# A change to a kernel

A Trainium2 kernel in raw Bass. Each change is traced through the code before it is run; then its result is given, and at the end why.

## The inputs

From the reference program:

~~~python
kernel_name = 'mk_adaln_attn_ffn_d1_seqx_r8_6bf23b'
~~~

The reference program's inputs, by name, type and shape:

~~~text
x: float32 [2, 512, 128]
cond_8: float32 [2, 8]
L0_cond_W_up: float32 [8, 256, 128]
L0_cond_b_up: float32 [8, 256]
L0_cond_W_gate: float32 [8, 256, 128]
L0_cond_b_gate: float32 [8, 256]
L0_cond_W_down: float32 [8, 128, 256]
L0_cond_b_down: float32 [8, 128]
L0_attn_Wq: float32 [128, 128]
L0_attn_bq: float32 [128]
L0_attn_Wk: float32 [128, 128]
L0_attn_bk: float32 [128]
L0_attn_Wv: float32 [128, 128]
L0_attn_bv: float32 [128]
L0_attn_Wo: float32 [128, 128]
L0_attn_bo: float32 [128]
L0_attn_conv_w: float32 [16, 16, 3]
L0_attn_conv_b: float32 [16]
L0_cond2_W_base: float32 [128, 128]
L0_cond2_b_base: float32 [128]
L0_cond2_As: float32 [8, 16, 128]
L0_cond2_Bs: float32 [8, 128, 16]
L0_ffn_wg: float32 [128, 8]
L0_ffn_w1: float32 [8, 128, 512]
L0_ffn_b1: float32 [8, 512]
L0_ffn_w2: float32 [8, 512, 128]
L0_ffn_b2: float32 [8, 128]
~~~

## The kernel

This version passes the check below. Parts that the changes do not touch are left out, as marked.

~~~python
import numpy as np
import concourse.bass as bass
from concourse import mybir
from contextlib import ExitStack
B, S, C = 2, 512, 128
H, DH, TAPS = 16, 8, 3
E, HE, HID = 8, 256, 512
T = B * S
NT = T // 128
QT = S // 128
G = 4
NG = H // G
U = G * QT
RING = 8
AHEAD = 4
TURN = 3
STAGES = 14
CAP = T // E
VW = 32
NJ = HID // 128
BQ, BK, BO, BB, CW = 0, 1, 2, 3, 4
CB = CW + H * TAPS
B1 = CB + H
WG = B1 + E * NJ
LW = WG + E
BV = LW + B
NCOLS = BV + C
WU, WGT, WD, EB = 0, HE, 2 * HE, 2 * HE + 2 * C
EW = EB + 5
ID, TRI, IO8, IP, IOTA = 0, 128, 256, 264, 272
NCONST = IOTA + E * CAP
def build(nc, cond, wexp, xT, wqkvo, lora, cols, b2row, w1, w2, consts, out):
    f32, f32r = mybir.dt.float32, mybir.dt.float32r
    u32 = mybir.dt.uint32
    ALU, ACT, AX = mybir.AluOpType, mybir.ActivationFunctionType, mybir.AxisListType
    with ExitStack() as ctx:
        def sb(name, shape, dt=f32):
            return ctx.enter_context(nc.sbuf_tensor(name, shape, dt))
        def sem(name):
            return ctx.enter_context(nc.semaphore(name))
        banks = [ctx.enter_context(nc.psum_tensor(n, [128, 512], f32))
                 for n in ("sc0", "sc1", "sc2", "sc3", "tp0", "tp1", "pvbank", "misc")]
        SC, TP, PV, MISC = banks[0:4], banks[4:6], banks[6], banks[7]
# ... lines 44 to 48 left out
        xTs = sb("xTs", [128, T])
# ... lines 50 to 52 left out
        weff = sb("weff", [128, B, 128])
        col = sb("col", [128, NCOLS])
# ... lines 55 to 57 left out
        cst = sb("cst", [128, NCONST])
        ones = sb("ones", [128, 128])
        ident, tri = cst[:, ID:ID + 128], cst[:, TRI:TRI + 128]
        RAW = sb("RAW", [128, NG, S])
        yT, q32 = RAW[:, 0:B, :], RAW[:, B, :]
        Qh = sb("Qh", [128, B, S], f32r)
        Ql = sb("Ql", [128, B, S], f32r)
        Kp = sb("Kp", [128, B, S + 2])
        V = sb("V", [128, B, QT, H, DH])
# ... lines 67 to 75 left out
        nbias = sb("nbias", [128, RING])
        Pb = sb("Pb", [128, RING, S])
        PT = sb("PT", [128, G, QT, S])
        rec = sb("rec", [128, NG, QT, G])
        O = sb("O", [128, QT, C])
        OT = sb("OT", [128, S])
        x1T = sb("x1T", [128, S])
        X1 = sb("X1", [128, NT, C])
        zT = sb("zT", [128, S])
        Zh = sb("Zh", [128, NT, C], f32r)
        Zl = sb("Zl", [128, NT, C], f32r)
        lg = sb("lg", [128, QT, E])
# ... lines 88 to 94 left out
        SR = sb("SR", [128, T])
        D = sb("D", [128, NT, T], f32r)
# ... lines 97 to 102 left out
        DT = flat[:, 0:1024]
        HT = [flat[:, 1024 + 512 * i:1536 + 512 * i].rearrange("p (j s) -> p j s", j=NJ) for i in range(2)]
        CT = flat[:, 2048:3072]
        OUT = flat[:, 3072:4096].rearrange("p (t m) -> p t m", t=NT)
# ... lines 107 to 115 left out
        def _(sp):
            sp.dma_start(condS[:, :], cond).then_inc(s["cond"], 16)
            sp.dma_start(xTs[:, :], xT).then_inc(s["xt"], 16)
            sp.wait_ge(s["cidx"], B)
            for b in range(B):
# ... lines 121 to 131 left out
        def _(pool):
            pool.memset(ones[:, :], 1.0).then_inc(s["ones"], 1)
            for b in range(B):
                pool.memset(Kp[:, b, 0:1], 0.0).then_inc(s["kpad"], 1)
                pool.memset(Kp[:, b, S + 1:S + 2], 0.0).then_inc(s["kpad"], 1)
            pool.memset(Vst[:, :, :, DH:DH + 1], 1.0).then_inc(s["vpad"], 1)
            pool.memset(Vst[:, :, :, DH + 1:VW], 0.0).then_inc(s["vpad"], 1)
            pool.wait_ge(s["cols"], 16)
            def fetch_taps(hd, o, n):
                src = col[:, CW + TAPS * o:CW + TAPS * (o + 1)] if isinstance(o, int) else \
                    col[:, bass.ds(CW + TAPS * o, TAPS)]
                pool.wait_ge(s["d"], hd)
                pool.tensor_copy(cwS[:, n, :], src).then_inc(s["cw"], 1)
            def low_half(hd, n):
                pool.wait_ge(s["cw"], hd + 3)
                pool.wait_ge(s["hi"], hd + 1)
                pool.tensor_tensor(Kl[:, n, :], kc[:, :], Kh[:, n, :].bitcast(f32), ALU.subtract)\
                    .then_inc(s["lo"], 1)
            def outer_taps(hd, b, n):
                pool.tensor_scalar(ta[:, :], Kp[:, b, 0:S], cwS[:, n, 0:1], 1.0, ALU.mult, ALU.mult)\
                    .then_inc(s["ac"], 1)
                pool.tensor_scalar(tc_[:, :], Kp[:, b, 2:S + 2], cwS[:, n, 2:3], 1.0, ALU.mult, ALU.mult)\
                    .then_inc(s["ac"], 1)
                pool.wait_ge(s["ac"], 2 * hd + 2)
                if not isinstance(hd, int) or hd >= 2:
                    pool.wait_ge(s["kc"], hd - 1)
                pool.tensor_tensor(td[:, n, :], ta[:, :], tc_[:, :], ALU.add).then_inc(s["d"], 1)
# ... lines 159 to 188 left out
        def _(act):
            act.dma_start(col[:, :], cols).then_inc(s["cols"], 16)
            act.dma_start(wq[:, :, :], wqkvo).then_inc(s["wq"], 16)
            act.dma_start(lo_w[:, :, :], lora).then_inc(s["lora"], 16)
            act.dma_start(cst[:, :], consts).then_inc(s["cst"], 16)
            def high_first(hd):
                act.wait_ge(s["kc"], hd + 1)
                act.activation(Kh[:, hd, :], kc[:, :], ACT.Copy).then_inc(s["hi"], 1)
# ... lines 197 to 199 left out
            for b in range(B):
# ... lines 201 to 212 left out
                act.wait_ge(s["qev"], b + 1)
                act.activation(Qh[:, b, :], q32[:, :], ACT.Copy).then_inc(s["qhi"], 1)
            high_first(1)
            def high_half(hd, n):
                act.wait_ge(s["kc"], hd + 1)
                act.wait_ge(s["sc"], QT * (hd - 1))
                act.activation(Kh[:, n, :], kc[:, :], ACT.Copy).then_inc(s["hi"], 1)
            def exp(n, k):
                act.wait_ge(s["mx"], n + 2)
                act.activation(Pb[:, k, :], Pb[:, k, :], ACT.Exp, bias=nbias[:, k:k + 1], scale=-1.0)\
                    .then_inc(s["ex"], 1)
            def stage_values(b, g):
                act.wait_ge(s["pv"], H * b + G * g + 1)
                src = V[:, b, :, bass.ds(G * g, G), :] if not isinstance(g, int) else \
                    V[:, b, :, G * g:G * g + G, :]
                act.activation(Vst[:, :, :, 0:DH], src, ACT.Copy).then_inc(s["vst"], 1)
            def after(b, k):
                tiles = slice(QT * b, QT * (b + 1))
                by_token = MISC[:, :].rearrange("p (t m) -> p t m", t=QT)
                if k == 4:
                    act.wait_ge(s["o2t"], b + 1)
                    act.activation(OT[:, :], MISC[:, :], ACT.Copy).then_inc(s["ote"], 1)
                elif k == 6:
                    act.wait_ge(s["xtr"], b + 1)
                    act.activation(X1[:, tiles, :], by_token, ACT.Copy).then_inc(s["xte"], 1)
                elif k == 8:
                    act.wait_ge(s["ztr"], b + 1)
                    act.activation(Zh[:, tiles, :], by_token, ACT.Copy).then_inc(s["zhi"], 1)
                elif k == 9:
                    act.wait_ge(s["nl"], b + 1)
                    act.activation(es[:, :, :], lg[:, :, :], ACT.Exp).then_inc(s["nla"], 1)
                elif k == 11:
                    act.wait_ge(s["srm"], b + 1)
                    act.activation(SR[:, S * b:S * (b + 1)], MISC[:, :], ACT.Copy).then_inc(s["sre"], 1)
            def unit(b, g, u):
                n = U * (NG * b + g) + u
                hd = H * b + G * g + u // QT
                if u % QT == 0 and (not isinstance(g, int) or hd + 2 < B * H):
                    high_half(hd + 2, (u // QT) % 2)
                if not isinstance(g, int) or n + AHEAD < U * NG * B:
                    exp(n + AHEAD, (u + AHEAD) % RING)
                if b == 1 and isinstance(g, int) and g == 0 and u >= 4:
                    after(0, u - 4)
                if u % 2 == 1:
                    act.wait_ge(s["tp"], n + 2)
                    act.activation(PT[:, u // QT % G, :, (u % QT) * 128:(u % QT + 1) * 128],
                                   TP[1][:, :].rearrange("p (k q) -> p k q", k=QT), ACT.Copy)\
                        .then_inc(s["eva"], 1)
                if u == 3:
                    stage_values(b, g)
            act.wait_ge(s["vev"], B)
            act.wait_ge(s["vpad"], 2)
            for k in range(AHEAD):
                exp(k, k)
            for u in range(TURN):
                unit(0, 0, u)
            with act.Fori(0, NG - 1) as g:
                for u in range(TURN, U + TURN):
                    unit(0, g, u)
            for u in range(TURN, U):
                unit(0, NG - 1, u)
            for u in range(U + TURN):
                unit(1, 0, u)
            with act.Fori(1, NG - 1) as g:
                for u in range(TURN, U + TURN):
                    unit(1, g, u)
            for u in range(TURN, U):
                unit(1, NG - 1, u)
            for k in range(STAGES):
# ... lines 282 to 284 left out
            for e in range(E):
                if e % 2 == 0:
# ... lines 287 to 289 left out
                    for j in range(NJ):
                        act.activation(HT[0][:, j, :], SC[2][:, j * 128:(j + 1) * 128], ACT.Relu,
                                       bias=col[:, B1 + NJ * e + j:B1 + NJ * e + j + 1]).then_inc(s["heva"], 1)
                act.wait_ge(s["eom"], e + 1)
                act.activation(EOh[:, e, :], TP[e % 2][:, 0:C], ACT.Copy).then_inc(s["eoh"], 1)
            act.wait_ge(s["cmb"], 1)
            act.activation(CT[:, 0:512], PV[:, :], ACT.Copy).then_inc(s["ctea"], 1)
        @block.vector
        def _(dve):
            dve.memset(nbias[:, 0:1], 0.0).then_inc(s["evd"], 1)
            dve.memset(nbias[:, 1:2], 0.0).then_inc(s["raw"], 1)
            dve.memset(nbias[:, 2:3], 0.0).then_inc(s["mx"], 1)
            dve.memset(spare[:, 0:2], 0.0).then_inc(s["spare"], 1)
            dve.wait_ge(s["cond"], 16)
            for b in range(B):
                dve.max(cmax[:, 8 * b:8 * b + 8], condS[:, E * b:E * b + E]).then_inc(s["cmax"], 1)
# ... lines 306 to 311 left out
            for b in range(B):
                dve.tensor_scalar(bs[:, b, :], lo_w[:, 1, :], col[:, LW + b:LW + b + 1], 2.0,
                                  ALU.mult, ALU.mult).then_inc(s["bsc"], 1)
            for b in range(B):
                dve.wait_ge(s[f"we{b}"], 16)
                dve.tensor_scalar(hb[:, b, :], we[:, b, EB:EB + 2], 0.5, None, ALU.mult).then_inc(s["hb"], 1)
            for b in range(B):
                dve.wait_ge(s["wefmm"], b + 1)
                dve.tensor_tensor(weff[:, b, :], MISC[:, 0:C], lo_w[:, 2, :], ALU.add).then_inc(s["wefe"], 1)
            def middle_tap(hd, b, o, n):
                at = CW + TAPS * o + 1
                w = col[:, at:at + 1] if isinstance(o, int) else col[:, bass.ds(at, 1)]
                dve.wait_ge(s["d"], hd + 1)
                dve.wait_ge(s["lo"], hd)
                dve.scalar_tensor_tensor(kc[:, :], Kp[:, b, 1:S + 1], w, td[:, n, :], ALU.mult, ALU.add)\
                    .then_inc(s["kc"], 1)
            for b in range(B):
# ... lines 329 to 334 left out
                for i in range(2):
                    dve.wait_ge(s["sm"], 2 * b + i + 1)
                    dve.wait_ge(s["mlp"], 4 * b + 3 + i)
                    dve.scalar_tensor_tensor(Hb[b][i], SC[2 + i][:, :], we[:, b, EB + 2 + i:EB + 3 + i],
                                             Sb_[b][i], ALU.add, ALU.mult).then_inc(s["hm"], 1)
                dve.wait_ge(s["ymm"], b + 1)
                dve.tensor_scalar(yT[:, b, :], TP[0][:, :], we[:, b, EB + 4:EB + 5], None, ALU.add)\
# ... lines 342 to 346 left out
                dve.tensor_scalar(q32[:, :], TP[1][:, :], col[:, BQ:BQ + 1], -float(DH) ** -0.5,
                                  ALU.add, ALU.mult).then_inc(s["qev"], 1)
                dve.wait_ge(s["vmm"], b + 1)
                bv = col[:, BV:BV + C].rearrange("p (h d) -> p h d", d=DH)
# ... lines 351 to 357 left out
            def maximum(n, k, o):
                cb = col[:, CB + o:CB + o + 1] if isinstance(o, int) else col[:, bass.ds(CB + o, 1)]
                dve.wait_ge(s["sc"], n + 1)
                dve.tensor_scalar(Pb[:, k, :], SC[k % 4][:, :], cb, None, ALU.subtract, ALU.min,
                                  accum_out=nbias[:, k:k + 1]).then_inc(s["mx"], 1)
            def raw_out(b, g):
                dve.wait_ge(s["pv"], H * b + G * g + G + 1)
                dst = RAW[:, g:g + 1, :] if isinstance(g, int) else RAW[:, bass.ds(g, 1), :]
                dve.tensor_copy(dst, PV[:, :].rearrange("p (a q) -> p a q", a=1)).then_inc(s["raw"], 1)
            def over_experts(a):
                return a.rearrange("p (t a) -> p t a", a=1).broadcast_to([128, QT, E])
            io8 = cst[:, IO8:IO8 + E].rearrange("p (a e) -> p a e", a=1).broadcast_to([128, QT, E])
            lmax, ssum, rs, gmax, idx, pos, keep, s1 = (r1[:, i, :] for i in range(8))
            def after(b, k):
                tiles = slice(QT * b, QT * (b + 1))
                n = [14 * b + (9 if k == 10 else 0)]
                def step(ins):
                    n[0] += 1
                    ins.then_inc(s["nr"], 1)
                    dve.wait_ge(s["nr"], n[0])
                if k < 4:
                    dve.wait_ge(s["otr"], NG * b + k + 1)
                    t = MISC[:, :].rearrange("p (j t w) -> p t j w", j=G, t=QT)
                    dve.reciprocal(rec[:, k, :, :], t[:, :, :, DH]).then_inc(s["rcp"], 1)
                    dve.wait_ge(s["rcp"], NG * b + k + 1)
                    r = rec[:, k, :, :].rearrange("p t (j a) -> p t j a", a=1)
                    dve.tensor_tensor(O[:, :, k * G * DH:(k + 1) * G * DH].rearrange("p t (j d) -> p t j d", d=DH),
                                      t[:, :, :, 0:DH], r.broadcast_to([128, QT, G, DH]), ALU.mult)\
                        .then_inc(s["on"], 1)
                elif k == 5:
                    dve.wait_ge(s["wo"], b + 1)
                    dve.scalar_tensor_tensor(x1T[:, :], MISC[:, :], col[:, BO:BO + 1], xTs[:, S * b:S * (b + 1)],
                                             ALU.add, ALU.add).then_inc(s["x1"], 1)
                elif k == 7:
                    dve.wait_ge(s["zmm"], b + 1)
                    dve.tensor_scalar(zT[:, :], MISC[:, :], col[:, BB:BB + 1], None, ALU.add).then_inc(s["zte"], 1)
                elif k == 8:
                    dve.wait_ge(s["zhi"], b + 1)
                    dve.tensor_tensor(Zl[:, tiles, :], MISC[:, :].rearrange("p (t m) -> p t m", t=QT),
                                      Zh[:, tiles, :].bitcast(f32), ALU.subtract).then_inc(s["zlo"], 1)
                elif k == 9:
                    L = MISC[:, 0:QT * E].rearrange("p (t e) -> p t e", e=E)
                    dve.wait_ge(s["lgm"], b + 1)
                    step(dve.tensor_reduce(lmax, L, AX.X, ALU.max))
                    dve.tensor_tensor(lg[:, :, :], L, over_experts(lmax), ALU.subtract).then_inc(s["nl"], 1)
                    dve.wait_ge(s["nla"], b + 1)
                    step(dve.tensor_reduce(ssum, es[:, :, :], AX.X, ALU.add))
# ... lines 405 to 409 left out
                    step(dve.tensor_reduce(idx, eq[:, :, :], AX.X, ALU.min))
                    step(dve.tensor_scalar(s1, idx, float(E), None, ALU.add))
                    dve.tensor_tensor(mask[:, tiles, :], io8, over_experts(s1), ALU.is_equal).then_inc(s["msk"], 1)
                elif k == 10:
                    dve.wait_ge(s["cum"], b + 1)
                    cum = MISC[:, 64:64 + QT * E].rearrange("p (t e) -> p t e", e=E)
                    step(dve.tensor_tensor(eq[:, :, :], cum, mask[:, tiles, :], ALU.mult))
                    step(dve.tensor_reduce(pos, eq[:, :, :], AX.X, ALU.add))
                    step(dve.tensor_scalar(keep, pos, float(CAP), None, ALU.is_le))
                    dve.tensor_tensor(gval[:, tiles], gmax, keep, ALU.mult).then_inc(s["rt"], 1)
                    step(dve.scalar_tensor_tensor(s1, idx, float(CAP), pos, ALU.mult, ALU.add))
                    step(dve.tensor_tensor(s1, s1, keep, ALU.mult))
                    dve.tensor_scalar(slot[:, tiles], s1, -1.0, None, ALU.add).then_inc(s["slt"], 1)
                    dve.wait_ge(s["slt"], b + 1)
                    for q in range(QT):
                        dve.tensor_scalar(diag[:, q, :], ident, slot[:, QT * b + q:QT * b + q + 1], None, ALU.mult)\
                            .then_inc(s["dg"], 1)
                elif k >= 11:
                    for t in {11: (0, 1), 12: (2,), 13: (3,)}.get(k, ()):
                        t += QT * b
                        dve.tensor_scalar(D[:, t, :], cst[:, IOTA:IOTA + T], slot[:, t:t + 1], None, ALU.is_equal)\
                            .then_inc(s["disp0"], 1)
            def unit(b, g, u):
                n = U * (NG * b + g) + u
                m, j = u + AHEAD, u // QT
                if not isinstance(g, int) or n + AHEAD < U * NG * B:
                    over = isinstance(g, int) and G * g + m // QT >= H
                    maximum(n + AHEAD, m % RING, G * g + m // QT - (H if over else 0))
                if b == 1 and isinstance(g, int) and g == 0 and u >= 4:
                    after(0, u - 4)
                if u % 2 == 0:
                    dve.wait_ge(s["tp"], n + 2)
                    dve.tensor_copy(PT[:, j % G, :, (u % QT) * 128:(u % QT + 1) * 128],
                                    TP[0][:, :].rearrange("p (k q) -> p k q", k=QT))\
                        .then_inc(s["evd"], 1)
                if u % QT == 2 and (not isinstance(g, int) or H * b + G * g + j + 3 < B * H):
                    over = isinstance(g, int) and G * g + j + 3 >= H
                    middle_tap(H * b + G * g + j + 3, b + 1 if over else b,
                               G * g + j + 3 - (H if over else 0), (j + 1) % 2)
                if u == U + 2:
                    if isinstance(g, int) and b:
                        dve.wait_ge(s["otr"], NG * b)
                    raw_out(b, g)
                elif u == 2 and b == 1:
                    raw_out(0, NG - 1)
            middle_tap(1, 0, 1, 1)
            for k in range(AHEAD):
                maximum(k, k, 0)
            middle_tap(2, 0, 2, 0)
            for u in range(TURN):
                unit(0, 0, u)
            with dve.Fori(0, NG - 1) as g:
                for u in range(TURN, U + TURN):
                    unit(0, g, u)
            for u in range(TURN, U):
                unit(0, NG - 1, u)
            dve.wait_ge(s["cst"], 16)
            for u in range(U + TURN):
                unit(1, 0, u)
            with dve.Fori(1, NG - 1) as g:
                for u in range(TURN, U + TURN):
                    unit(1, g, u)
            for u in range(TURN, U):
                unit(1, NG - 1, u)
            raw_out(1, NG - 1)
            for k in range(STAGES):
                after(1, k)
            dve.wait_ge(s["dsp"], 2)
            dve.tensor_copy(DT[:, 512:1024], SC[1][:, :]).then_inc(s["dted"], 1)
            dve.wait_ge(s["sre"], B)
            def spread(e):
                dve.tensor_scalar(D[:, e, :], SR[:, :], cst[:, IP + e:IP + e + 1], None, ALU.is_equal)\
                    .then_inc(s["dt2"], 1)
# ... lines 483 to 495 left out
            dve.wait_ge(s["cmb"], 2)
            dve.tensor_copy(CT[:, 512:1024], MISC[:, :]).then_inc(s["cted"], 1)
            for t in range(NT):
                dve.wait_ge(s["ftr"], t // QT + 1)
                bank = SC[t // QT]
                dve.scalar_tensor_tensor(OUT[:, t, :], bank[:, (t % QT) * 128:(t % QT + 1) * 128],
                                         gval[:, t:t + 1], X1[:, t, :], ALU.mult, ALU.add).then_inc(s["fo"], 1)
        @block.tensor
        def _(pe):
            pe.wait_ge(s["lora"], 16)
            for b in range(B):
                pe.wait_ge(s["bsc"], b + 1)
                if b:
                    pe.wait_ge(s["wefe"], b)
                pe.matmul(MISC[:, 0:C], lo_w[:, 0, :], bs[:, b, :], start=True, stop=True).then_inc(s["wefmm"], 1)
            pe.wait_ge(s["xt"], 16)
            pe.wait_ge(s["wq"], 16)
            for b in range(B):
# ... lines 514 to 525 left out
                for i in range(2):
                    pe.wait_ge(s["hm"], 2 * b + i + 1)
                    mm = pe.matmul(TP[0][:, :], we[:, b, WD + i * C:WD + (i + 1) * C], Hb[b][i],
                                   start=(i == 0), stop=(i == 1))
                mm.then_inc(s["ymm"], 1)
                pe.wait_ge(s["yev"], b + 1)
                if b:
                    pe.wait_ge(s["kev"], b)
                pe.matmul(PV[:, :], wq[:, 1, :], yT[:, b, :], start=True, stop=True).then_inc(s["kmm"], 1)
                if b:
                    pe.wait_ge(s["qev"], b)
                pe.matmul(TP[1][:, :], wq[:, 0, :], yT[:, b, :], start=True, stop=True).then_inc(s["qmm"], 1)
                if b == 0:
                    pe.wait_ge(s["wefe"], B)
                else:
                    pe.wait_ge(s["vev"], b)
                for k in range(QT):
                    mm = pe.matmul(MISC[:, k * 128:(k + 1) * 128], yT[:, b, k * 128:(k + 1) * 128], wq[:, 2, :],
                                   start=True, stop=True)
                mm.then_inc(s["vmm"], 1)
            def scores(n, hd, b, u):
                k, q = u % 4, u % QT
                qh, ql = Qh[:, b, q * 128:(q + 1) * 128], Ql[:, b, q * 128:(q + 1) * 128]
                h2 = (u // QT) % 2
                if q == 0:
                    pe.wait_ge(s["hi"], hd + 1)
                    pe.wait_ge(s["lo"], hd + 1)
                pe.wait_ge(s["mx"], n - 2)
                pe.matmul(SC[k][:, :], ql, Kh[:, h2, :], start=True, stop=False)
                pe.matmul(SC[k][:, :], qh, Kl[:, h2, :], start=False, stop=False)
                pe.matmul(SC[k][:, :], qh, Kh[:, h2, :], start=False, stop=True).then_inc(s["sc"], 1)
            def outputs(hd, j, gi):
                pe.wait_ge(s["evd"], 2 * hd + 3)
                pe.wait_ge(s["eva"], 2 * hd + 3)
                if j == 0:
                    pe.wait_ge(s["vst"], gi + 1)
                    pe.wait_ge(s["raw"], gi + 1)
                for k in range(QT):
                    for t in range(QT):
                        mm = pe.matmul(PV[32 * t:32 * t + VW, 128 * j:128 * (j + 1)], Vst[:, k, j, :],
                                       PT[:, j, k, 128 * t:128 * (t + 1)], start=(k == 0), stop=(k == QT - 1))
                mm.then_inc(s["pv"], 1)
            def after(b, k):
                def turn(src, name):
                    for q in range(QT):
                        mm = pe.transpose(MISC[:, q * 128:(q + 1) * 128], src(q), ident)
                    mm.then_inc(s[name], 1)
                if k < 4:
                    if k:
                        pe.wait_ge(s["on"], NG * b + k)
                    elif b:
                        pe.wait_ge(s["sre"], b)
                    pe.wait_ge(s["raw"], NG * (b + 1) + 1)
                    turn(lambda j: RAW[:, k, j * 128:(j + 1) * 128], "otr")
                elif k == 4:
                    pe.wait_ge(s["on"], NG * (b + 1))
                    turn(lambda q: O[:, q, :], "o2t")
                elif k == 5:
                    pe.wait_ge(s["ote"], b + 1)
                    pe.matmul(MISC[:, :], wq[:, 3, :], OT[:, :], start=True, stop=True).then_inc(s["wo"], 1)
                elif k == 6:
                    pe.wait_ge(s["x1"], b + 1)
                    turn(lambda q: x1T[:, q * 128:(q + 1) * 128], "xtr")
                elif k == 7:
                    pe.wait_ge(s["xte"], b + 1)
                    pe.matmul(MISC[:, :], weff[:, b, :], x1T[:, :], start=True, stop=True).then_inc(s["zmm"], 1)
                elif k == 8:
                    pe.wait_ge(s["zte"], b + 1)
                    turn(lambda q: zT[:, q * 128:(q + 1) * 128], "ztr")
                elif k == 9:
                    pe.wait_ge(s["zlo"], b + 1)
                    for q in range(QT):
                        mm = pe.matmul(MISC[:, q * E:(q + 1) * E], zT[:, q * 128:(q + 1) * 128],
                                       col[:, WG:WG + E], start=True, stop=True)
                    mm.then_inc(s["lgm"], 1)
                elif k == 10:
                    pe.wait_ge(s["msk"], b + 1)
                    for q in range(QT):
                        t = QT * b + q
                        for p in range(t + 1):
                            mm = pe.matmul(MISC[:, 64 + q * E:64 + (q + 1) * E], ones[:, :] if p < t else tri,
                                           mask[:, p, :], start=(p == 0), stop=(p == t))
                    mm.then_inc(s["cum"], 1)
                elif k == 11:
                    pe.wait_ge(s["dg"], QT * (b + 1))
                    pe.matmul(MISC[:, :], ones[:, :], diag, start=True, stop=True).then_inc(s["srm"], 1)
            def unit(b, g, u):
                gi = NG * b + g
                n, m = U * gi + u, u + AHEAD
                if not isinstance(g, int) or n + AHEAD < U * NG * B:
                    over = isinstance(g, int) and G * g + m // QT >= H
                    scores(n + AHEAD, H * b + G * g + m // QT, b + 1 if over else b, m)
                pe.wait_ge(s["ex"], n + 2)
                pe.wait_ge(s["evd" if u % 2 == 0 else "eva"], (U // 2) * gi + u // 2 + 1)
                for k in range(QT):
                    mm = pe.transpose(TP[u % 2][:, k * 128:(k + 1) * 128],
                                      Pb[:, u % RING, k * 128:(k + 1) * 128], ident)
                mm.then_inc(s["tp"], 1)
                if u % QT == 1 and not (isinstance(g, int) and b + g == 0 and u == 1):
                    outputs(H * b + G * g + u // QT - 1, (u // QT - 1) % G, gi - (1 if u == 1 else 0))
                if b == 1 and isinstance(g, int) and g == 0 and u >= 3:
                    after(0, u - 3)
            pe.wait_ge(s["cst"], 16)
            pe.wait_ge(s["ones"], 1)
            pe.wait_ge(s["hm"], 2 * B)
            pe.transpose(TP[0][:, 0:128], ones[:, :], ident).then_inc(s["tp"], 1)
            pe.transpose(TP[0][:, 128:256], ones[:, :], ident).then_inc(s["pv"], 1)
            for k in range(AHEAD):
                if k == 0:
                    pe.wait_ge(s["qhi"], B)
                    pe.wait_ge(s["qlo"], B)
# ... lines 637 to 641 left out
                pe.matmul(SC[k][:, :], qh, Kl[:, 0, :], start=False, stop=False)
                pe.matmul(SC[k][:, :], qh, Kh[:, 0, :], start=False, stop=True).then_inc(s["sc"], 1)
            for u in range(TURN):
                unit(0, 0, u)
            with pe.Fori(0, NG - 1) as g:
                for u in range(TURN, U + TURN):
                    unit(0, g, u)
            for u in range(TURN, U):
                unit(0, NG - 1, u)
            for u in range(U + TURN):
                unit(1, 0, u)
            with pe.Fori(1, NG - 1) as g:
                for u in range(TURN, U + TURN):
                    unit(1, g, u)
            for u in range(TURN, U):
                unit(1, NG - 1, u)
            outputs(B * H - 1, G - 1, B * NG - 1)
            for k in range(STAGES):
                after(1, k)
            for h in range(2):
                for t in range(NT):
# ... lines 663 to 666 left out
                    mm = pe.matmul(SC[h][:, :], Zh[:, t, :], D[:, t, 512 * h:512 * (h + 1)],
                                   start=False, stop=(t == NT - 1))
                mm.then_inc(s["dsp"], 1)
            def up(e):
                pe.wait_ge(s["dtea"], 1)
                pe.wait_ge(s["dted"], 1)
                if e >= 2:
                    pe.wait_ge(s[("heva", "hevd")[e % 2]], NJ * (e // 2))
                for j in range(NJ):
                    mm = pe.matmul(SC[2 + e % 2][:, j * 128:(j + 1) * 128], w1s[:, e, j * 128:(j + 1) * 128],
                                   DT[:, e * CAP:(e + 1) * CAP], start=True, stop=True)
                mm.then_inc(s["hmm"], 1)
            def down(e):
                pe.wait_ge(s[("heva", "hevd")[e % 2]], NJ * (e // 2 + 1))
                if e >= 2:
                    pe.wait_ge(s["eol"], e - 1)
                bank = TP[e % 2][:, 0:C]
                pe.matmul(bank, ones[0:1, :], b2s[0:1, e * C:(e + 1) * C], start=True, stop=False)
                for j in range(NJ):
                    mm = pe.matmul(bank, HT[e % 2][:, j, :], w2s[:, e, j, :], start=False, stop=(j == NJ - 1))
                mm.then_inc(s["eom"], 1)
            def combine(e):
                pe.wait_ge(s["eol"], e + 1)
                pe.wait_ge(s["dt2"], e + 1)
                for h, bank in enumerate((PV, MISC)):
                    pe.matmul(bank[:, :], EOl[:, e, :], D[:, e, 512 * h:512 * (h + 1)], start=(e == 0), stop=False)
                    mm = pe.matmul(bank[:, :], EOh[:, e, :], D[:, e, 512 * h:512 * (h + 1)],
                                   start=False, stop=(e == E - 1))
                    if e == E - 1:
                        mm.then_inc(s["cmb"], 1)
            pe.wait_ge(s["w1"], 16)
            pe.wait_ge(s["w2"], 16)
            pe.wait_ge(s["b2"], 16)
            pe.wait_ge(s["sre"], B)
            up(0)
            for e in range(E):
# ... lines 703 to 714 left out
def kernel(**a):
# ... lines 716 to 753 left out
    args = [nc.dram_tensor(k, v.shape, mybir.dt.from_np(v.dtype), kind="ExternalInput").ap()
            for k, v in arrays.items()]
    out = nc.dram_tensor("out", (T, C), mybir.dt.float32, kind="ExternalOutput").ap()
# ... lines 757 to 760 left out
~~~

## The check

Each version is built for the chip and then run in the instruction-level simulator with its race detector on. The run must end, and the outputs must be finite and agree with the reference within bounds. A version can fail by a data race, a semaphore race, a deadlock, NaN or inf, wrong values, a read of memory that it has not written, or a refusal by the build. The simulator fills memory that was never written with NaN and refuses most reads of bytes that still belong to an earlier tile.

## Change 1, to the kernel above

~~~diff
--- before.py
+++ after.py
@@ -13,8 +13,11 @@
 U = G * QT
 RING = 8
 AHEAD = 4
-TURN = 3
-STAGES = 14
+TURN = 5
+STAGES = 10
+AT_PE = {(0, 5): 0, (0, 7): 1, (0, 9): 2, (0, 11): 3, (0, 13): 4, (1, 0): 5, (NG - 1, 5): 6, (NG - 1, 8): 7}
+AT_ACT = {(0, 6): 0, (0, 10): 2, (0, 14): 4, (1, 1): 5, (NG - 1, 10): 7}
+AT_DVE = {(0, 8): 1, (0, 12): 3, (0, 15): 4, (1, 1): 5, (NG - 1, 6): 6, (NG - 1, 8): 8, (NG - 1, 11): 9}
 CAP = T // E
 VW = 32
 NJ = HID // 128
@@ -58,8 +61,9 @@
         cst = sb("cst", [128, NCONST])
         ones = sb("ones", [128, 128])
         ident, tri = cst[:, ID:ID + 128], cst[:, TRI:TRI + 128]
-        RAW = sb("RAW", [128, NG, S])
-        yT, q32 = RAW[:, 0:B, :], RAW[:, B, :]
+        RAW = sb("RAW", [128, S])
+        q32 = RAW
+        yT = sb("yT", [128, B, S])
         Qh = sb("Qh", [128, B, S], f32r)
         Ql = sb("Ql", [128, B, S], f32r)
         Kp = sb("Kp", [128, B, S + 2])
@@ -76,12 +80,11 @@
         nbias = sb("nbias", [128, RING])
         Pb = sb("Pb", [128, RING, S])
         PT = sb("PT", [128, G, QT, S])
-        rec = sb("rec", [128, NG, QT, G])
+        rec = sb("rec", [128, QT, G])
         O = sb("O", [128, QT, C])
         OT = sb("OT", [128, S])
-        x1T = sb("x1T", [128, S])
+        x1T, zT = yT[:, 0, :], yT[:, 1, :]
         X1 = sb("X1", [128, NT, C])
-        zT = sb("zT", [128, S])
         Zh = sb("Zh", [128, NT, C], f32r)
         Zl = sb("Zl", [128, NT, C], f32r)
         lg = sb("lg", [128, QT, E])
@@ -229,37 +232,37 @@
             def after(b, k):
                 tiles = slice(QT * b, QT * (b + 1))
                 by_token = MISC[:, :].rearrange("p (t m) -> p t m", t=QT)
-                if k == 4:
+                if k == 0:
                     act.wait_ge(s["o2t"], b + 1)
                     act.activation(OT[:, :], MISC[:, :], ACT.Copy).then_inc(s["ote"], 1)
-                elif k == 6:
+                elif k == 2:
                     act.wait_ge(s["xtr"], b + 1)
                     act.activation(X1[:, tiles, :], by_token, ACT.Copy).then_inc(s["xte"], 1)
-                elif k == 8:
+                elif k == 4:
                     act.wait_ge(s["ztr"], b + 1)
                     act.activation(Zh[:, tiles, :], by_token, ACT.Copy).then_inc(s["zhi"], 1)
-                elif k == 9:
+                elif k == 5:
                     act.wait_ge(s["nl"], b + 1)
                     act.activation(es[:, :, :], lg[:, :, :], ACT.Exp).then_inc(s["nla"], 1)
-                elif k == 11:
+                elif k == 7:
                     act.wait_ge(s["srm"], b + 1)
                     act.activation(SR[:, S * b:S * (b + 1)], MISC[:, :], ACT.Copy).then_inc(s["sre"], 1)
             def unit(b, g, u):
                 n = U * (NG * b + g) + u
                 hd = H * b + G * g + u // QT
-                if u % QT == 0 and (not isinstance(g, int) or hd + 2 < B * H):
-                    high_half(hd + 2, (u // QT) % 2)
-                if not isinstance(g, int) or n + AHEAD < U * NG * B:
-                    exp(n + AHEAD, (u + AHEAD) % RING)
-                if b == 1 and isinstance(g, int) and g == 0 and u >= 4:
-                    after(0, u - 4)
                 if u % 2 == 1:
                     act.wait_ge(s["tp"], n + 2)
                     act.activation(PT[:, u // QT % G, :, (u % QT) * 128:(u % QT + 1) * 128],
                                    TP[1][:, :].rearrange("p (k q) -> p k q", k=QT), ACT.Copy)\
                         .then_inc(s["eva"], 1)
+                if not isinstance(g, int) or n + AHEAD < U * NG * B:
+                    exp(n + AHEAD, (u + AHEAD) % RING)
+                if u % QT == 0 and (not isinstance(g, int) or hd + 2 < B * H):
+                    high_half(hd + 2, (u // QT) % 2)
                 if u == 3:
                     stage_values(b, g)
+                if b == 1 and isinstance(g, int):
+                    after(0, AT_ACT.get((g, u)))
             act.wait_ge(s["vev"], B)
             act.wait_ge(s["vpad"], 2)
             for k in range(AHEAD):
@@ -268,14 +271,14 @@
                 unit(0, 0, u)
             with act.Fori(0, NG - 1) as g:
                 for u in range(TURN, U + TURN):
-                    unit(0, g, u)
+                    unit(0, g + u // U, u % U)
             for u in range(TURN, U):
                 unit(0, NG - 1, u)
             for u in range(U + TURN):
-                unit(1, 0, u)
+                unit(1, u // U, u % U)
             with act.Fori(1, NG - 1) as g:
                 for u in range(TURN, U + TURN):
-                    unit(1, g, u)
+                    unit(1, g + u // U, u % U)
             for u in range(TURN, U):
                 unit(1, NG - 1, u)
             for k in range(STAGES):
@@ -299,6 +302,7 @@
             dve.memset(nbias[:, 0:1], 0.0).then_inc(s["evd"], 1)
             dve.memset(nbias[:, 1:2], 0.0).then_inc(s["raw"], 1)
             dve.memset(nbias[:, 2:3], 0.0).then_inc(s["mx"], 1)
+            dve.memset(nbias[:, 3:4], 0.0).then_inc(s["on"], 1)
             dve.memset(spare[:, 0:2], 0.0).then_inc(s["spare"], 1)
             dve.wait_ge(s["cond"], 16)
             for b in range(B):
@@ -361,41 +365,46 @@
                 dve.tensor_scalar(Pb[:, k, :], SC[k % 4][:, :], cb, None, ALU.subtract, ALU.min,
                                   accum_out=nbias[:, k:k + 1]).then_inc(s["mx"], 1)
             def raw_out(b, g):
-                dve.wait_ge(s["pv"], H * b + G * g + G + 1)
-                dst = RAW[:, g:g + 1, :] if isinstance(g, int) else RAW[:, bass.ds(g, 1), :]
-                dve.tensor_copy(dst, PV[:, :].rearrange("p (a q) -> p a q", a=1)).then_inc(s["raw"], 1)
+                dve.wait_ge(s["pv"], H * b + G * g + 1)
+                dve.wait_ge(s["otr"], NG * b + g)
+                dve.tensor_copy(RAW[:, :], PV[:, :]).then_inc(s["raw"], 1)
+            def normalise(b, g):
+                dve.wait_ge(s["otr"], NG * b + g + 1)
+                t = MISC[:, :].rearrange("p (j t w) -> p t j w", j=G, t=QT)
+                dve.reciprocal(rec[:, :, :], t[:, :, :, DH]).then_inc(s["rcp"], 1)
+                dve.wait_ge(s["rcp"], NG * b + g)
+                r = rec[:, :, :].rearrange("p t (j a) -> p t j a", a=1)
+                if isinstance(g, int):
+                    at = (g - 1) % NG * G * DH
+                    dst = O[:, :, at:at + G * DH]
+                else:
+                    dst = O[:, :, bass.ds(G * DH * (g - 1), G * DH)]
+                dve.tensor_tensor(dst.rearrange("p t (j d) -> p t j d", d=DH),
+                                  t[:, :, :, 0:DH], r.broadcast_to([128, QT, G, DH]), ALU.mult)\
+                    .then_inc(s["on"], 1)
             def over_experts(a):
                 return a.rearrange("p (t a) -> p t a", a=1).broadcast_to([128, QT, E])
             io8 = cst[:, IO8:IO8 + E].rearrange("p (a e) -> p a e", a=1).broadcast_to([128, QT, E])
             lmax, ssum, rs, gmax, idx, pos, keep, s1 = (r1[:, i, :] for i in range(8))
             def after(b, k):
                 tiles = slice(QT * b, QT * (b + 1))
-                n = [14 * b + (9 if k == 10 else 0)]
+                n = [14 * b + (9 if k == 6 else 0)]
                 def step(ins):
                     n[0] += 1
                     ins.then_inc(s["nr"], 1)
                     dve.wait_ge(s["nr"], n[0])
-                if k < 4:
-                    dve.wait_ge(s["otr"], NG * b + k + 1)
-                    t = MISC[:, :].rearrange("p (j t w) -> p t j w", j=G, t=QT)
-                    dve.reciprocal(rec[:, k, :, :], t[:, :, :, DH]).then_inc(s["rcp"], 1)
-                    dve.wait_ge(s["rcp"], NG * b + k + 1)
-                    r = rec[:, k, :, :].rearrange("p t (j a) -> p t j a", a=1)
-                    dve.tensor_tensor(O[:, :, k * G * DH:(k + 1) * G * DH].rearrange("p t (j d) -> p t j d", d=DH),
-                                      t[:, :, :, 0:DH], r.broadcast_to([128, QT, G, DH]), ALU.mult)\
-                        .then_inc(s["on"], 1)
-                elif k == 5:
+                if k == 1:
                     dve.wait_ge(s["wo"], b + 1)
-                    dve.scalar_tensor_tensor(x1T[:, :], MISC[:, :], col[:, BO:BO + 1], xTs[:, S * b:S * (b + 1)],
+                    dve.scalar_tensor_tensor(x1T, MISC[:, :], col[:, BO:BO + 1], xTs[:, S * b:S * (b + 1)],
                                              ALU.add, ALU.add).then_inc(s["x1"], 1)
-                elif k == 7:
+                elif k == 3:
                     dve.wait_ge(s["zmm"], b + 1)
-                    dve.tensor_scalar(zT[:, :], MISC[:, :], col[:, BB:BB + 1], None, ALU.add).then_inc(s["zte"], 1)
-                elif k == 8:
+                    dve.tensor_scalar(zT, MISC[:, :], col[:, BB:BB + 1], None, ALU.add).then_inc(s["zte"], 1)
+                elif k == 4:
                     dve.wait_ge(s["zhi"], b + 1)
                     dve.tensor_tensor(Zl[:, tiles, :], MISC[:, :].rearrange("p (t m) -> p t m", t=QT),
                                       Zh[:, tiles, :].bitcast(f32), ALU.subtract).then_inc(s["zlo"], 1)
-                elif k == 9:
+                elif k == 5:
                     L = MISC[:, 0:QT * E].rearrange("p (t e) -> p t e", e=E)
                     dve.wait_ge(s["lgm"], b + 1)
                     step(dve.tensor_reduce(lmax, L, AX.X, ALU.max))
@@ -410,7 +419,7 @@
                     step(dve.tensor_reduce(idx, eq[:, :, :], AX.X, ALU.min))
                     step(dve.tensor_scalar(s1, idx, float(E), None, ALU.add))
                     dve.tensor_tensor(mask[:, tiles, :], io8, over_experts(s1), ALU.is_equal).then_inc(s["msk"], 1)
-                elif k == 10:
+                elif k == 6:
                     dve.wait_ge(s["cum"], b + 1)
                     cum = MISC[:, 64:64 + QT * E].rearrange("p (t e) -> p t e", e=E)
                     step(dve.tensor_tensor(eq[:, :, :], cum, mask[:, tiles, :], ALU.mult))
@@ -424,9 +433,8 @@
                     for q in range(QT):
                         dve.tensor_scalar(diag[:, q, :], ident, slot[:, QT * b + q:QT * b + q + 1], None, ALU.mult)\
                             .then_inc(s["dg"], 1)
-                elif k >= 11:
-                    for t in {11: (0, 1), 12: (2,), 13: (3,)}.get(k, ()):
-                        t += QT * b
+                elif k in (8, 9):
+                    for t in range(QT * b + 2 * (k - 8), QT * b + 2 * (k - 7)):
                         dve.tensor_scalar(D[:, t, :], cst[:, IOTA:IOTA + T], slot[:, t:t + 1], None, ALU.is_equal)\
                             .then_inc(s["disp0"], 1)
             def unit(b, g, u):
@@ -435,8 +443,8 @@
                 if not isinstance(g, int) or n + AHEAD < U * NG * B:
                     over = isinstance(g, int) and G * g + m // QT >= H
                     maximum(n + AHEAD, m % RING, G * g + m // QT - (H if over else 0))
-                if b == 1 and isinstance(g, int) and g == 0 and u >= 4:
-                    after(0, u - 4)
+                if b == 1 and isinstance(g, int):
+                    after(0, AT_DVE.get((g, u)))
                 if u % 2 == 0:
                     dve.wait_ge(s["tp"], n + 2)
                     dve.tensor_copy(PT[:, j % G, :, (u % QT) * 128:(u % QT + 1) * 128],
@@ -446,12 +454,11 @@
                     over = isinstance(g, int) and G * g + j + 3 >= H
                     middle_tap(H * b + G * g + j + 3, b + 1 if over else b,
                                G * g + j + 3 - (H if over else 0), (j + 1) % 2)
-                if u == U + 2:
-                    if isinstance(g, int) and b:
-                        dve.wait_ge(s["otr"], NG * b)
-                    raw_out(b, g)
-                elif u == 2 and b == 1:
-                    raw_out(0, NG - 1)
+                if not (isinstance(g, int) and b + g == 0):
+                    if u == 2:
+                        raw_out(b, g)
+                    elif u == 4:
+                        normalise(b, g)
             middle_tap(1, 0, 1, 1)
             for k in range(AHEAD):
                 maximum(k, k, 0)
@@ -460,18 +467,19 @@
                 unit(0, 0, u)
             with dve.Fori(0, NG - 1) as g:
                 for u in range(TURN, U + TURN):
-                    unit(0, g, u)
+                    unit(0, g + u // U, u % U)
             for u in range(TURN, U):
                 unit(0, NG - 1, u)
             dve.wait_ge(s["cst"], 16)
             for u in range(U + TURN):
-                unit(1, 0, u)
+                unit(1, u // U, u % U)
             with dve.Fori(1, NG - 1) as g:
                 for u in range(TURN, U + TURN):
-                    unit(1, g, u)
+                    unit(1, g + u // U, u % U)
             for u in range(TURN, U):
                 unit(1, NG - 1, u)
-            raw_out(1, NG - 1)
+            raw_out(1, NG)
+            normalise(1, NG)
             for k in range(STAGES):
                 after(1, k)
             dve.wait_ge(s["dsp"], 2)
@@ -565,40 +573,41 @@
                         mm = pe.matmul(PV[32 * t:32 * t + VW, 128 * j:128 * (j + 1)], Vst[:, k, j, :],
                                        PT[:, j, k, 128 * t:128 * (t + 1)], start=(k == 0), stop=(k == QT - 1))
                 mm.then_inc(s["pv"], 1)
+            def turn(src, name):
+                for q in range(QT):
+                    mm = pe.transpose(MISC[:, q * 128:(q + 1) * 128], src(q), ident)
+                mm.then_inc(s[name], 1)
+            def by_token(b, g):
+                pe.wait_ge(s["on"], NG * b + g)
+                if b and not isinstance(g, int):
+                    pe.wait_ge(s["nl"], 1)
+                elif b and g:
+                    pe.wait_ge(s["sre" if g == NG else "nl"], 1)
+                pe.wait_ge(s["raw"], NG * b + g + 1)
+                turn(lambda j: RAW[:, j * 128:(j + 1) * 128], "otr")
             def after(b, k):
-                def turn(src, name):
-                    for q in range(QT):
-                        mm = pe.transpose(MISC[:, q * 128:(q + 1) * 128], src(q), ident)
-                    mm.then_inc(s[name], 1)
-                if k < 4:
-                    if k:
-                        pe.wait_ge(s["on"], NG * b + k)
-                    elif b:
-                        pe.wait_ge(s["sre"], b)
-                    pe.wait_ge(s["raw"], NG * (b + 1) + 1)
-                    turn(lambda j: RAW[:, k, j * 128:(j + 1) * 128], "otr")
-                elif k == 4:
-                    pe.wait_ge(s["on"], NG * (b + 1))
+                if k == 0:
+                    pe.wait_ge(s["on"], NG * (b + 1) + 1)
                     turn(lambda q: O[:, q, :], "o2t")
-                elif k == 5:
+                elif k == 1:
                     pe.wait_ge(s["ote"], b + 1)
                     pe.matmul(MISC[:, :], wq[:, 3, :], OT[:, :], start=True, stop=True).then_inc(s["wo"], 1)
-                elif k == 6:
+                elif k == 2:
                     pe.wait_ge(s["x1"], b + 1)
                     turn(lambda q: x1T[:, q * 128:(q + 1) * 128], "xtr")
-                elif k == 7:
+                elif k == 3:
                     pe.wait_ge(s["xte"], b + 1)
-                    pe.matmul(MISC[:, :], weff[:, b, :], x1T[:, :], start=True, stop=True).then_inc(s["zmm"], 1)
-                elif k == 8:
+                    pe.matmul(MISC[:, :], weff[:, b, :], x1T, start=True, stop=True).then_inc(s["zmm"], 1)
+                elif k == 4:
                     pe.wait_ge(s["zte"], b + 1)
                     turn(lambda q: zT[:, q * 128:(q + 1) * 128], "ztr")
-                elif k == 9:
+                elif k == 5:
                     pe.wait_ge(s["zlo"], b + 1)
                     for q in range(QT):
                         mm = pe.matmul(MISC[:, q * E:(q + 1) * E], zT[:, q * 128:(q + 1) * 128],
                                        col[:, WG:WG + E], start=True, stop=True)
                     mm.then_inc(s["lgm"], 1)
-                elif k == 10:
+                elif k == 6:
                     pe.wait_ge(s["msk"], b + 1)
                     for q in range(QT):
                         t = QT * b + q
@@ -606,7 +615,7 @@
                             mm = pe.matmul(MISC[:, 64 + q * E:64 + (q + 1) * E], ones[:, :] if p < t else tri,
                                            mask[:, p, :], start=(p == 0), stop=(p == t))
                     mm.then_inc(s["cum"], 1)
-                elif k == 11:
+                elif k == 7:
                     pe.wait_ge(s["dg"], QT * (b + 1))
                     pe.matmul(MISC[:, :], ones[:, :], diag, start=True, stop=True).then_inc(s["srm"], 1)
             def unit(b, g, u):
@@ -623,13 +632,16 @@
                 mm.then_inc(s["tp"], 1)
                 if u % QT == 1 and not (isinstance(g, int) and b + g == 0 and u == 1):
                     outputs(H * b + G * g + u // QT - 1, (u // QT - 1) % G, gi - (1 if u == 1 else 0))
-                if b == 1 and isinstance(g, int) and g == 0 and u >= 3:
-                    after(0, u - 3)
+                if u == 3 and not (isinstance(g, int) and b + g == 0):
+                    by_token(b, g)
+                if b == 1 and isinstance(g, int):
+                    after(0, AT_PE.get((g, u)))
             pe.wait_ge(s["cst"], 16)
             pe.wait_ge(s["ones"], 1)
             pe.wait_ge(s["hm"], 2 * B)
             pe.transpose(TP[0][:, 0:128], ones[:, :], ident).then_inc(s["tp"], 1)
             pe.transpose(TP[0][:, 128:256], ones[:, :], ident).then_inc(s["pv"], 1)
+            pe.transpose(TP[0][:, 256:384], ones[:, :], ident).then_inc(s["otr"], 1)
             for k in range(AHEAD):
                 if k == 0:
                     pe.wait_ge(s["qhi"], B)
@@ -645,17 +657,18 @@
                 unit(0, 0, u)
             with pe.Fori(0, NG - 1) as g:
                 for u in range(TURN, U + TURN):
-                    unit(0, g, u)
+                    unit(0, g + u // U, u % U)
             for u in range(TURN, U):
                 unit(0, NG - 1, u)
             for u in range(U + TURN):
-                unit(1, 0, u)
+                unit(1, u // U, u % U)
             with pe.Fori(1, NG - 1) as g:
                 for u in range(TURN, U + TURN):
-                    unit(1, g, u)
+                    unit(1, g + u // U, u % U)
             for u in range(TURN, U):
                 unit(1, NG - 1, u)
             outputs(B * H - 1, G - 1, B * NG - 1)
+            by_token(1, NG)
             for k in range(STAGES):
                 after(1, k)
             for h in range(2):
~~~

### Trace

1. The diff in order.
- Constants: `TURN` 3→5, `STAGES` 14→10, tables `AT_PE`, `AT_ACT`, `AT_DVE` keyed by (g, u).
- Buffers: `RAW` shrinks to `[128, S]` and `q32` aliases it. `yT` is its own buffer. `rec` loses its group axis. `x1T`, `zT` alias `yT[:, 0]`, `yT[:, 1]`.
- ACT: stages renumbered, the `unit` order becomes evacuate, exp, high half, and `after` comes from the table. Loops call `unit(b, g + u // U, u % U)`.
- DVE: a fourth memset increments `on`. `raw_out` reuses one `RAW`, and a new `normalise` reads MISC, writes `rec` and `O`. Stages are renumbered, with `raw_out` at u=2 and `normalise` at u=4.
- PE: new `by_token` turns `RAW` into MISC at u=3. Stages are renumbered, a seed transpose increments `otr`, and there is a tail `by_token(1, NG)`.

2. Group indices. With b=0, `Fori(0, 3)` runs u=5..20, so u//U adds 1 for u=0..4 of the next group. `normalise` sees g=1..3 and the `O` offset 32*(g-1) is 0, 32, 64. `normalise(1, 0)` has int g: (-1)%4*32 = 96. `normalise(1, 4)` gives 3%4*32 = 96. For b=1 the int calls cover g=0 and g=1 with u≤4, and g=3 with u≥5. Every table key, including (1,0), (1,1) and (3,5)..(3,11), lies inside an int-g call. A missing key gives `after(0, None)`, which matches no branch.

3. Semaphore `on`. The memset makes 1. `normalise(0,1..3)` make 2, 3, 4, `normalise(1,0)` makes 5, `(1,1..3)` make 6, 7, 8, and `(1,4)` makes 9. `by_token(b,g)` waits for 4b+g: `(0,1)` for 1, `(0,2)` for 2, `(1,0)` for 4, `(1,4)` for 8. `after(0,0)` waits for `NG * (b + 1) + 1` = 5 and `after(1,0)` for 9. Each value names the previous `normalise`.

4. Semaphore `otr`. The seed makes 1 and `by_token(0,1)` makes 2. `raw_out(0,1)` waits for 1, `raw_out(0,2)` for 2, so single `RAW` is overwritten only after its turn. `normalise(0,1)` waits for 2. `raw_out(1,0)` waits for 4, made by `by_token(0,3)`. `rcp` starts at 0: `normalise(0,1)` waits for 1 and `normalise(1,0)` for 4, its own reciprocal each time. The skill's Vector page says a same-engine read after write needs the semaphore, and it is there.

5. PV. `raw_out(1,0)` waits for `pv` ≥ 17, which is the seed plus 16 outputs. `outputs` with j=0 sits at u=5 and waits for `raw` ≥ gi+1. For gi=1 that is 2, made by `raw_out(0,1)` at u=2. The bank is free before it is rewritten. The u=1 call carries j=3 of the previous group, so all four heads are in before the copy.

6. Could the new ACT order lock? At an odd unit n, ACT waits for `tp` ≥ n+2. PE unit n needs `ex` ≥ n+2, done at ACT unit n-4, and for a new head `hi` of that head, issued one head earlier. `high_half` waits for `sc` ≥ n+4, and scores 0..n+3 precede PE unit n. At DVE (1,1), `maximum` comes before stage 5, so the ACT exp is fed before DVE waits for `nla`. PE (1,0) already issued the logits. No cycle appears.

7. Aliases. `x1T` is written at (1,0,8), long after PE read `yT` for the projections. DVE waits for `wo` right before it writes `x1T`, and PE issues that matmul after those reads. `RAW` over `q32`: PE waits for `qhi` and `qlo` before the scores, and `raw_out` waits for `pv`. Both close.

8. MISC is now shared by per-group turns and batch 0's chain. Writer by writer for b=1:
- `by_token(1,0)` at u=3 waits for `on` ≥ 4, so the reads of `normalise(0,3)` are over.
- stage 0 at (0,5) waits for `on` ≥ 5, so `normalise(1,0)` is over.
- stages 1, 2, 3, 4 wait for `ote`, `x1`, `xte`, `zte`, each the reader of the preceding content.
- stage 5 at (1,0) waits for `zlo` ≥ 1, which comes after `zhi`. Good.
- `by_token(1,1)` waits for `on` ≥ 5 and `nl` ≥ 1, so the logits are read. `(1,2)` and `(1,3)` wait for `on` ≥ 6 and 7.
- stage 6 at (3,5) waits only with `pe.wait_ge(s["msk"], b + 1)`, that is `msk` ≥ 1. That increment came from DVE stage 5 at (1,1), two groups earlier.

9. Who reads MISC last before stage 6? PE (3,3) runs `by_token(1,3)`, filling all 512 columns and making `otr` 8. DVE (3,4) runs `normalise(1,3)`: the reciprocal over `t[:, :, :, DH]` and the product over `t[:, :, :, 0:DH]`. Stage 6 writes `MISC[:, 64 + q * E:...]`, columns 64..95, which belong to j=0, t=2. Column 64+DH and columns 64..71 are read by `normalise`. The bytes overlap, and the bank and quadrants are shared.

10. Does some other wait between PE (3,3) and stage 6 imply `on` ≥ 8? Numbers, with gi=7:
- PE (3,4), n=116: `mx` ≥ 118, from `maximum(116)` in DVE (3,0). `hi`, `lo` ≥ 31, from head 30, whose `middle_tap` is at g=2, u=14. `ex` ≥ 118, from ACT (3,0). `evd` ≥ 59, from the DVE (3,2) evacuation.
- PE (3,5), n=117: `mx` ≥ 119, from DVE (3,1). `ex` ≥ 119, from ACT (3,1). `eva` ≥ 59, from ACT (3,3), whose `tp` wait names PE and whose exp names `maximum(119)` or earlier.
- `outputs(28, 0, 7)`: `evd` ≥ 59, `eva` ≥ 59, `vst` ≥ 8, `raw` ≥ 8. `raw` 8 is `raw_out(1,3)` in DVE (3,2).
The latest DVE instruction named is at (3,2) or (3,3). `normalise(1,3)` follows the (3,4) evacuation, so none of them covers it. `on` ≥ 8 is first awaited by PE in `by_token(1, NG)`, after stages 6 and 7.

11. Does the reader wait for the writer instead? `normalise` waits for `otr` ≥ 8, before stage 6 only. DVE's `cum` wait is at (3,6). So neither direction is ordered. The skill's PSUM page says a TensorE write and a VectorE read of one bank × quadrant at once is an error, and wants a semaphore guard per bank.

12. The rest. Stage 7 at (3,8) waits for `dg`, which DVE issues after the `cum` reads. `by_token(1,4)` waits for `sre` ≥ 1 and `on` ≥ 8. Batch 1's tail stage 0 waits for `on` ≥ 9, and its stages run in chain, so stage 6 there is safe. The hole is only batch 0's stage 6.

13. Weighing. Counts, indices and progress hold. The fault met first is the cumulative-count matmul of stage 6 at (1,3,5) overwriting MISC columns that `normalise(1,3)` at DVE (3,4) still reads with no ordering wait. The forecast is a data race on MISC. The remaining doubt is only whether a left-out line supplies an order.

Verdict before the run: it fails with a data race (chance of passing: 7 in 100).

### Result

The version failed with a data race.

~~~text
PsumBankConflict: PSUM bank conflict (core 0): PE WRITE(misc) and the earlier DVE READ(misc) both use PSUM bank 7, partitions 0-31, and nothing orders them: the earlier instruction is DVE instruction #284 and engine PE is only synchronized with DVE instructions through #280.
Prior Instruction I-1688 : DVE TensorTensor out=[dt.float32@O_set:R[DVE_tmp_1693][[512, 128], [128, 4], [1, 32]]] in=[dt.float32@misc_set:[[512, 128], [32, 4], [128, 4], [1, 8]], dt.float32@rec_set:[[16, 128], [1, 16], [0, 8]]] op=AluOpType.mult  update:S[s_on]++1
Current Instruction I-3256 :  PE Matmult wait:S[s_msk]>=1 out=[dt.float32@misc_set+64:[[512, 128], [1, 8]]] in=[dt.float32@mask_set:[[64, 128], [1, 8]], dt.float32@cst_set+128:[[1296, 128], [1, 128]]] start_tensor_calc=True stop_tensor_calc=True tile_size=(128, 128) tile_position=(0, 0) 
~~~

## Trying a fix

Steps 9 to 11 of the trace found this. I-3256 is the matmul into `misc_set+64` that waits only for `s_msk` >= 1. I-1688 is the product in `normalise(1, 3)`, DVE #284, past #280. PE needs `on` >= 8 before stage 6 writes.

~~~diff
--- before.py
+++ after.py
@@ -609,4 +609,5 @@
                     mm.then_inc(s["lgm"], 1)
                 elif k == 6:
+                    pe.wait_ge(s["on"], NG * B)
                     pe.wait_ge(s["msk"], b + 1)
                     for q in range(QT):
~~~

The seed and seven calls of `normalise` bring `on` to 8 = `NG * B`, so batch 0's stage 6 follows both reads. DVE (3,4) needs only scores, transposes and `otr` from PE up to (3,4), so PE (3,5) can wait without a cycle. The ninth increment needs the later `by_token(1, NG)`. In the tail the wait is already met. The remaining risk is another fault, hidden until now, in a left-out line or a reused buffer. Chance of passing: 90 in 100.

The patched version passed the check.

The run confirms that waiting for `on` ≥ 8 ahead of stage 6 satisfies the check without a deadlock; the patched version was not run on a chip. The patch cures the fault. It gives up the overlap of batch 0's count matmuls, and the PE work queued behind them, with `normalise(1, 3)`. In the tail it adds no order, since stage 0 already waited for 9. The line would serve as well directly after the `msk` wait.

## Why change 1 failed

The deciding rule is the checker's: two engines' accesses to one PSUM bank and quadrant need an order. The Trainium skill's PSUM page agrees: simultaneous access raises `PSUM_COLLISION` and can spoil reads. Before the change, no token turn stood between the `msk` increment and stage 6, so `msk` sufficed.

Columns 64 to 71 also overlap, so late reads could take counts instead of attention sums. The results on a chip could therefore be wrong, but this was not run on one.

The trace in hindsight. The forecast was right, and by the real cause. Steps 8 to 11 decided it, and they hold. One sentence of step 3 is too broad: the 1 that `by_token(0, 1)` waits for is the memset's increment, not that of a previous `normalise`. The forecast does not depend on it. For n = 116 and 117, `mx` 118 and 119, `evd` and `eva` 59, `raw` 8, `otr` 8 and `on` 8 agree with the code.

The `ex` and `eva` sources in step 10 rest on starting counts that no printed line shows. The first result settles the doubt in step 13, whether a left-out line orders the pair. The patched version's pass also shows that the ACT reordering in step 6 does not deadlock in the check, and that stage 7 and batch 1's tail need no further wait to pass it.

To carry over. When stages that share a PSUM bank are spread among recurring users of that bank, list the bank's accesses in the new order and check that each access, read or write, is ordered, directly or through a chain of waits, after the other engines' accesses that now come before it, since a wait on its old predecessor may already be met.
